# Rescheduling the span accumulation, degree sums, segment-maximum steps and incoming-weight sums of the two-layer GNN kernel

A Trainium2 kernel in raw Bass, reviewed for correctness before it was run.

## The reference

~~~python
import numpy as np
import jax
import jax.numpy as jnp
def _softmax(x, axis=-1):
    return jax.nn.softmax(x, axis=axis)
def _gelu(x):
    return jax.nn.gelu(x, approximate=True)
def _silu(x):
    return jax.nn.silu(x)
def _sigmoid(x):
    return jax.nn.sigmoid(x)
def _layernorm(x, axis=-1, eps=1e-05):
    m = jnp.mean(x, axis=axis, keepdims=True)
    v = jnp.var(x, axis=axis, keepdims=True)
    return (x - m) / jnp.sqrt(v + eps)
def _scatter_add(tgt, idx, src, axis=0):
    return tgt.at[idx].add(src)
def _segment_sum(src, seg, n):
    return jax.ops.segment_sum(src, seg, n)
kernel_name = 'mk_gnn_preln_d2_gnn_r32_e559c8'
def setup_inputs(seed: int=0):
    np.random.seed(seed)
    _w = jnp.asarray
    def _rec_inputs():
        import jax
        import jax.numpy as jnp
        _gk = jax.random.key(seed)
        x = -0.0003929 + 0.9999 * jax.random.normal(jax.random.fold_in(_gk, 1), (512, 1024), jnp.float32)
        src = jax.random.randint(jax.random.fold_in(_gk, 2), (8192,), 0, 512, jnp.int32)
        dst = jax.random.randint(jax.random.fold_in(_gk, 3), (8192,), 0, 512, jnp.int32)
        _o = jnp.argsort(dst, stable=True)
        src = src[_o]
        dst = dst[_o]
        edge_weight = jax.random.uniform(jax.random.fold_in(_gk, 12), (8192,), jnp.float32, 0.0, 0.999994)
        return (x, src, dst, edge_weight)
    x, src, dst, edge_weight = _rec_inputs()
    def _L0_gnn_setup():
        import jax, jax.numpy as jnp
        import numpy as np
        NH, NO = (128, 384)
        N = NH + NO
        E_HH, E_OO, E_HO = (256, 1280, 512)
        E = E_HH + E_OO + E_HO
        D = 1024
        key = jax.random.key(seed)
        ks = jax.random.split(key, 12)
        w = lambda k, s: jax.random.normal(k, s, jnp.float32) * 0.02
        return {'n_f': jax.random.normal(ks[0], (N, D), jnp.float32), 'W_hh': w(ks[1], (2 * D, D)), 'b_hh': jnp.zeros((D,), jnp.float32), 'W_oo': w(ks[2], (2 * D, D)), 'b_oo': jnp.zeros((D,), jnp.float32), 'W_ho': w(ks[3], (2 * D, D)), 'b_ho': jnp.zeros((D,), jnp.float32), 'W_a': w(ks[4], (D, 1)), 'b_a': jnp.zeros((1,), jnp.float32), 'W_hn': w(ks[5], (2 * D, D)), 'b_hn': jnp.zeros((D,), jnp.float32), 'W_on': w(ks[6], (2 * D, D)), 'b_on': jnp.zeros((D,), jnp.float32), 'edge_src': jax.random.randint(ks[7], (E,), 0, N, jnp.int32), 'edge_dst': jax.random.randint(ks[8], (E,), 0, N, jnp.int32)}
    _L0_gnn_all = _L0_gnn_setup()
    _L0_gnn_in = {k: v for k, v in _L0_gnn_all.items() if k in ('W_hh', 'b_hh', 'W_oo', 'b_oo', 'W_ho', 'b_ho', 'W_a', 'b_a', 'W_hn', 'b_hn', 'W_on', 'b_on')}
    del _L0_gnn_all
    def _L1_gnn_setup():
        import jax, jax.numpy as jnp
        import numpy as np
        N_NODES = 512
        N_EDGES = 4096
        D = 1024
        key = jax.random.key(seed)
        k_x, k_w, k_W, k_s, k_d = jax.random.split(key, 5)
        x = jax.random.normal(k_x, (N_NODES, D), dtype=jnp.float32)
        edge_w = jax.random.uniform(k_w, (N_EDGES,), dtype=jnp.float32)
        W = jax.random.normal(k_W, (D, D), dtype=jnp.float32) * (1.0 / np.sqrt(D))
        b = jnp.zeros((D,), dtype=jnp.float32)
        src = jax.random.randint(k_s, (N_EDGES,), 0, N_NODES)
        dst = jax.random.randint(k_d, (N_EDGES,), 0, N_NODES)
        return {'x': x, 'edge_w': edge_w, 'W': W, 'b': b, 'src': src, 'dst': dst}
    _L1_gnn_all = _L1_gnn_setup()
    _L1_gnn_in = {k: v for k, v in _L1_gnn_all.items() if k in ('W', 'b')}
    del _L1_gnn_all
    return {'x': x, 'src': src, 'dst': dst, 'edge_weight': edge_weight, 'L0_gnn_W_hh': _L0_gnn_in['W_hh'], 'L0_gnn_b_hh': _L0_gnn_in['b_hh'], 'L0_gnn_W_oo': _L0_gnn_in['W_oo'], 'L0_gnn_b_oo': _L0_gnn_in['b_oo'], 'L0_gnn_W_ho': _L0_gnn_in['W_ho'], 'L0_gnn_b_ho': _L0_gnn_in['b_ho'], 'L0_gnn_W_a': _L0_gnn_in['W_a'], 'L0_gnn_b_a': _L0_gnn_in['b_a'], 'L0_gnn_W_hn': _L0_gnn_in['W_hn'], 'L0_gnn_b_hn': _L0_gnn_in['b_hn'], 'L0_gnn_W_on': _L0_gnn_in['W_on'], 'L0_gnn_b_on': _L0_gnn_in['b_on'], 'L1_gnn_W': _L1_gnn_in['W'], 'L1_gnn_b': _L1_gnn_in['b']}
def reference(x, src, dst, edge_weight, L0_gnn_W_hh, L0_gnn_b_hh, L0_gnn_W_oo, L0_gnn_b_oo, L0_gnn_W_ho, L0_gnn_b_ho, L0_gnn_W_a, L0_gnn_b_a, L0_gnn_W_hn, L0_gnn_b_hn, L0_gnn_W_on, L0_gnn_b_on, L1_gnn_W, L1_gnn_b):
    import jax
    import jax.numpy as jnp
    def _L0_gnn_ref(n_f, W_hh, b_hh, W_oo, b_oo, W_ho, b_ho, W_a, b_a, W_hn, b_hn, W_on, b_on, edge_src, edge_dst):
        import jax, jax.numpy as jnp
        import numpy as np
        NH, NO = (128, 384)
        N = NH + NO
        E_HH, E_OO, E_HO = (256, 1280, 512)
        E = E_HH + E_OO + E_HO
        D = 1024
        feat = jnp.concatenate([n_f[edge_src], n_f[edge_dst]], axis=1)
        e_hh = jax.nn.relu(feat[:E_HH] @ W_hh + b_hh)
        e_oo = jax.nn.relu(feat[E_HH:E_HH + E_OO] @ W_oo + b_oo)
        e_ho = jax.nn.relu(feat[E_HH + E_OO:] @ W_ho + b_ho)
        e_f = jnp.concatenate([e_hh, e_oo, e_ho], axis=0)
        logit = (e_f @ W_a + b_a)[:, 0]
        m = jax.lax.stop_gradient(jax.ops.segment_max(logit, edge_dst, num_segments=N))
        ex = jnp.exp(logit - m[edge_dst])
        den = jax.ops.segment_sum(ex, edge_dst, num_segments=N)
        alpha = ex / den[edge_dst]
        z_f = jax.ops.segment_sum(alpha[:, None] * n_f[edge_src], edge_dst, num_segments=N)
        nf2 = jnp.concatenate([n_f, z_f], axis=1)
        h_new = jax.nn.relu(nf2[:NH] @ W_hn + b_hn)
        o_new = jax.nn.relu(nf2[NH:] @ W_on + b_on)
        return jnp.concatenate([h_new, o_new], axis=0)
    def _L1_gnn_ref(x, edge_w, W, b, src, dst):
        import jax, jax.numpy as jnp
        import numpy as np
        N_NODES = 512
        N_EDGES = 4096
        D = 1024
        n = x.shape[0]
        ones = jnp.ones_like(edge_w)
        w_out = jax.ops.segment_sum(edge_w, src, num_segments=n)
        w_in = jax.ops.segment_sum(edge_w, dst, num_segments=n)
        c = edge_w * jax.lax.rsqrt(w_out[src] * w_in[dst])
        deg_out = jnp.clip(jax.ops.segment_sum(ones, src, num_segments=n), 1.0)
        deg_in = jnp.clip(jax.ops.segment_sum(ones, dst, num_segments=n), 1.0)
        xs = x * jax.lax.rsqrt(deg_out)[:, None]
        msg = xs[src] * c[:, None]
        agg = jax.ops.segment_sum(msg, dst, num_segments=n)
        agg = agg * jax.lax.rsqrt(deg_in)[:, None]
        return jax.nn.relu(agg @ W + b)
    h = jnp.maximum(_layernorm(x, axis=-1), 0.0)
    x = x + _L0_gnn_ref(h, L0_gnn_W_hh, L0_gnn_b_hh, L0_gnn_W_oo, L0_gnn_b_oo, L0_gnn_W_ho, L0_gnn_b_ho, L0_gnn_W_a, L0_gnn_b_a, L0_gnn_W_hn, L0_gnn_b_hn, L0_gnn_W_on, L0_gnn_b_on, src, dst)
    h = jnp.maximum(_layernorm(x, axis=-1), 0.0)
    x = x + _L1_gnn_ref(h, edge_weight, L1_gnn_W, L1_gnn_b, src, dst)
    return x
_drawn_inputs = setup_inputs
def setup_inputs(seed=0):
    import zlib
    import numpy as np
    out = dict(_drawn_inputs(seed))
    spreads = {'L0_gnn_b_hh': (0.0, 2.0),
     'L0_gnn_b_oo': (0.0, 2.0),
     'L0_gnn_b_ho': (0.0, 0.8),
     'L0_gnn_b_hn': (0.0, 0.1),
     'L0_gnn_b_on': (0.0, 0.1),
     'L1_gnn_b': (0.0, 0.1)}
    factors = {'edge_weight': 38.599,
     'L0_gnn_W_hh': 8.0,
     'L0_gnn_W_oo': 8.0,
     'L0_gnn_W_ho': 6.522,
     'L0_gnn_W_a': 6.174,
     'L1_gnn_W': 3.171}
    for name, (base, spread) in spreads.items():
        noise = np.random.default_rng([zlib.crc32(name.encode()), seed]).standard_normal(out[name].shape)
        drawn = base * np.exp(spread * noise) if base else spread * noise
        out[name] = jnp.asarray(drawn.astype(out[name].dtype))
    for name, factor in factors.items():
        out[name] = (out[name] * factor).astype(out[name].dtype)
    return out
~~~

## The kernel before

This version passed the check below.

Parts that the change does not touch are left out, as marked.

~~~python
from contextlib import ExitStack
import concourse.bass as bass
from concourse import mybir
from concourse.alu_op_type import AluOpType as ALU
ACT = mybir.ActivationFunctionType
AX = mybir.AxisListType
F32, F32R, BF16, F16 = mybir.dt.float32, mybir.dt.float32r, mybir.dt.bfloat16, mybir.dt.float16
F8, U8, I32 = mybir.dt.float8e4, mybir.dt.uint8, mybir.dt.int32
P = 128
EPS = 1e-5
TINY = 1e-30
BIG = float(2 ** 20)
MARK = 64.0
MARK_F8 = 2.0
SPAN = 40
GROUP = 8
TILE_HH, TILE_OO = 2, 12
BLOCK_H = 1
def tile_order(T):
    first = 16
    runs = [(0, first, T - first)]
    runs.append((T - first, TILE_OO, first - TILE_OO))
# ... lines 23 to 32 left out
def build(nc, x, src, dst, edge_w, W_hh, b_hh, W_oo, b_oo, W_ho, b_ho, W_a, b_a, W_hn, b_hn, W_on, b_on,
          W_1, b_1, out):
    N, D = x.shape
    E = src.shape[0]
    B, K, T = N // P, D // P, E // P
    H = D // 2
    CT = 8
    NC = T // CT
    CE = CT * P
    RUNS = tile_order(T)
    TE = T - TILE_HH
    kind_of = lambda i: 0 if i < T - TILE_OO else 1
    kinds = [(W_ho, b_ho), (W_oo, b_oo)]
    UNITS = 2 * len(kinds)
    C_TOP = K * UNITS
    C_HH = C_TOP + 2 * K
    C_BOT = C_HH + 2 * K
    C_L1 = C_BOT + 2 * K
    C_END = C_L1 + K
    RAW = range(2 * K, C_BOT)
# ... lines 53 to 69 left out
    with ExitStack() as ctx:
        place = [(nc.sbuf_base + 31) // 32 * 32]
        size = {F32: 4, F32R: 4, I32: 4, BF16: 2, F16: 2, U8: 1}
        def sb(name, shape, dt, over=None):
            n = size[dt]
            for d in shape[1:]:
# ... lines 76 to 82 left out
        def sem(name):
            return ctx.enter_context(nc.semaphore(name))
        banks = ctx.enter_context(nc.psum_tensor("banks", [P, 8 * H], F32))
        bank = [banks[:, i * H:(i + 1) * H] for i in range(8)]
        xf, at = sb("xf", [P, B, D], F32)
        STAGE = 8
        stage, _ = sb("stage", [P, STAGE, H], F32, over=at)
        SLOTS = 4
# ... lines 91 to 103 left out
        ROWS, REPS = 5, 6
# ... lines 105 to 110 left out
        SPANS = -(-N // SPAN)
# ... lines 112 to 138 left out
        WORDS = -(-SPANS // 2)
# ... lines 140 to 162 left out
        deg_out, _ = sb("deg_out", [P, B], F32)
        wsum, _ = sb("wsum", [P, B], F32)
        sums, _ = sb("sums", [P, B, 4], F32)
        den, _ = sb("den", [P, B], F32)
# ... lines 167 to 173 left out
        table = [[nc.dram_tensor(f"table{k}{s}", [N, D], F32, kind="Internal").ap() for s in range(2)]
                 for k in range(3)]
        h_row = nc.dram_tensor("h_row", [N, D], F32, kind="Internal").ap()
        lift_row = nc.dram_tensor("lift_row", [NC, CT, P], F32, kind="Internal").ap()
# ... lines 178 to 182 left out
        w_in = [sem(f"w_in{s}") for s in range(SLOTS)]
        stored = [sem(f"stored{s}") for s in range(STAGE)]
        row_in = [sem(f"row_in{s}") for s in range(ROWS)]
        hi_done = sem("hi_done"); lo_done = sem("lo_done"); chunk_used = sem("chunk_used")
        bank_done = sem("bank_done"); evac = sem("evac")
        consts = sem("consts"); own = sem("dve_step"); consts2 = sem("pool_consts_own")
        idsf_ready = sem("idsf_ready"); ones_ready = sem("ones_ready"); ids_kept = sem("ids_kept"); idsT_ready = sem("idsT_ready"); ids_ready = sem("ids_ready")
        var_ready = sem("var_ready"); rstd_ready = sem("rstd_ready")
        h_pre = sem("h_pre"); h_ready = sem("h_ready"); hT_ready = sem("hT_ready")
        fT_hi_done = sem("fT_hi_done"); fT_lo_done = sem("fT_lo_done")
        member_done = sem("member_done"); count_done = sem("count_done"); edge_done = sem("edge_done")
        lift_ready = sem("lift_ready"); lift_out = sem("lift_out"); last_out = sem("last_out"); lift_in = sem("lift_in"); max_done = sem("max_done")
        span_ready = sem("span_ready"); span_full = sem("span_full"); span_out = sem("span_out"); folded = sem("folded"); deg_done = sem("deg_done"); src_made = sem("src_made"); own_act = sem("act_step");
        sums_out = sem("sums_out"); wsum_done = sem("wsum_done"); wsum_kept = sem("wsum_kept"); den_done = sem("den_done"); den_kept = sem("den_kept"); rden_ready = sem("rden_ready"); fdst_ready = sem("fdst_ready"); adjwT_ready = sem("adjwT_ready")
        wsum_ready = sem("wsum_ready"); wdeg_ready = sem("wdeg_ready"); fac_ready = sem("fac_ready")
        mpart_ready = sem("mpart_ready"); me_done = sem("me_done"); arg_ready = sem("arg_ready"); ex_ready = sem("ex_ready")
        adjT_hi_done = sem("adjT_hi_done"); adjT_lo_done = sem("adjT_lo_done")
        hn_hi_done = sem("hn_hi_done"); hn_lo_done = sem("hn_lo_done")
        z_done = sem("z_done"); x_again = sem("x_again")
        x2_step = sem("x2_step"); t_ready = sem("t_ready"); out_ready = sem("out_ready")
        out_stored = sem("out_stored")
        TOP, HH, BOT, L1 = UNITS, UNITS + 1, UNITS + 2, UNITS + 3
        first_chunk = {TOP: C_TOP, HH: C_HH, BOT: C_BOT, L1: C_L1}
        done_before = {TOP: 7 * UNITS, HH: 7 * UNITS + 6, BOT: 7 * UNITS + 9, L1: 7 * UNITS + 15}
        def bank_ready(eng, unit, j):
# ... lines 208 to 222 left out
        EDGES_BY = [0] * C_BOT
# ... lines 224 to 228 left out
            elif c < 36:
                n = 20 + 2 * (c - 31)
            elif c < 44:
                n = 28 + 13 * (c - 35) // 8
            elif c < 52:
                n = 41 + 5 * (c - 43) // 8
            else:
                n = 46 + 16 * (c - 51) // 12
            EDGES_BY[c] = n
        LIFT_AFTER = (24, 28, 33, 38, 43, 53, 59)
        SEND_AFTER = (25, 29, 34, 39, 44, 54, 60)
        FETCH_AFTER = (26, 30, 35, 40, 45, 55, 61)
        MAX_AFTER = (27, 32, 37, 42, 47, 57)
        LAST_MAX, ME_PE, ME_DVE, PARTS, EXP = 4, 7, 9, 11, 7
        FIRST_SRC, EARLY_SRC = 17, 3 * T // 8
        SRC_PAIRS = [*range(T // 4, T // 2), *range(T // 8, T // 4), *range(T // 8)]
        SP_LIFT = 7
        def send_lift(eng, c):
            eng.wait_ge(lift_ready, c + 1)
            for a in range(0, P, 32):
                eng.dma_start(lift_row[c, :, a:a + 32], liftT[a:a + CT, c % 2, :]).then_inc(
                    lift_out if c < NC - 1 else last_out, 16)
        def fetch_lift(eng, c):
            eng.wait_ge(*((lift_out, 16 * 4 * (c + 1)) if c < NC - 1 else (last_out, 16 * 4)))
            eng.wait_ge(count_done, 2 * B)
            if c >= 1:
# ... lines 255 to 264 left out
        AB = ((0, 0), (0, 1), (1, 0))
        fT, wS, hn, adjT = (fT_hi, fT_lo), (w_hi, w_lo), (hn_hi, hn_lo), (adjT_hi, adjT_lo)
        @block.sync
        def _(sp):
# ... lines 269 to 278 left out
            LEAD = 7
# ... lines 280 to 326 left out
        def _(pool):
            pool.memset(ident[:, :], 0.0).then_inc(consts2, 1)
            pool.iota(node_all[:, :], [[1, SPANS * SPAN]], base=0, channel_multiplier=0,
                      allow_small_or_imprecise_dtypes=True).then_inc(consts, 1)
            pool.iota(node_id[:, :], [[P, B]], base=0, channel_multiplier=1,
                      allow_small_or_imprecise_dtypes=True).then_inc(consts, 1)
            pool.memset(ones_f[:, :], 1.0).then_inc(consts, 1)
            pool.memset(zeros[:, :], 0.0).then_inc(consts, 1)
            pool.memset(nhalf[:, :], -0.5).then_inc(consts, 1)
            pool.memset(fold_m[:, :], 0.0).then_inc(consts2, 1)
            for p in range(3):
                pool.wait_ge(consts2, 2 + p)
                pool.affine_select(out=fold_m[:, :], in_=fold_m[:, :], compare_op=ALU.not_equal, fill=1.0, base=-p * SPAN,
                                   pattern=[[-1, SPAN]], channel_multiplier=1).then_inc(consts2, 1)
            pool.wait_ge(consts2, 5)
            pool.affine_select(out=ident[:, :], in_=ident[:, :], compare_op=ALU.not_equal, fill=1.0, base=0,
# ... lines 343 to 379 left out
        def _(act):
# ... lines 381 to 388 left out
            def hi(c):
                n = split_no(c)
                act.wait_ge(w_in[c % SLOTS], 16 * (c // SLOTS + 1))
                if n >= 4:
                    act.wait_ge(chunk_used, chunk_of(n - 4) + 1)
                act.activation(w_hi[:, n % 4, :], w_raw[:, c % SLOTS, :], ACT.Copy).then_inc(hi_done, 1)
            for a, arr in enumerate((src, dst, edge_w)):
                tgt = ids_row[:, a, :] if a < 2 else ids_rowf[:, a, :]
# ... lines 397 to 408 left out
            act.activation(ids_f[:, :, :], bank[K - 1][:, 0:3 * T].rearrange("p (a t) -> p a t", a=3), ACT.Copy
                           ).then_inc(ids_kept, 1)
            act.activation(tile_row[:, :], bank[K - 1][0:1, 3 * T:5 * T], ACT.Copy).then_inc(ids_kept, 1)
            for f in range(K):
                act.wait_ge(hT_ready, f + 1)
                act.activation(fT_hi[:, f, :], bank[f][:, :], ACT.Copy).then_inc(fT_hi_done, 1)
            hi(2)
            for c in range(REPS):
                dst_rep_load(c)
            hi(3)
            def evacuate(u):
                if u == 0:
                    act.wait_ge(h_out, 16)
                for j in range(8):
                    e = 8 * u + j
                    bank_ready(act, u, j)
                    if e >= STAGE:
                        act.wait_ge(stored[e % STAGE], 16 * (e // STAGE))
                    act.activation(stage[:, e % STAGE, :], bank[j][:, :], ACT.Copy).then_inc(evac, 1)
            def count_nodes(half, b):
                act.wait_ge(member_done, (half + 1) * NC // 2)
                if half or b:
                    act.wait_ge(count_done, half * B + b)
                act.activation(tally[:, :], member[:, b, half * (E // 2):(half + 1) * (E // 2)], ACT.Copy,
                               accum_out=count[:, b, half:half + 1]).then_inc(count_done, 1)
            def keep_edges(side):
                for g in range(K // 2):
                    act.wait_ge(hhT_ready, side * (K // 2) + g + 1)
                    act.activation(fT_raw[:, 2 * g:2 * g + 2, side * 2 * P:(side + 1) * 2 * P],
                                   bank[4 + g].rearrange("p (f e) -> p f e", f=2), ACT.Copy).then_inc(hh_raw_done, 1)
            def pick(n):
                pair = SRC_PAIRS[n]
                if n == 0:
                    act.wait_ge(chunk_used, 2 * K)
                else:
                    act.wait_ge(src_made, n)
                if pair == T // 8:
                    act.wait_ge(fT_raw_done, K // 2)
                if pair < T // 8:
                    act.wait_ge(chunk_used, C_HH + K + pair + 1)
                for r in range(2):
                    i = tile_at(2 * pair + r)
                    act.activation(pick_src[:, 2 * pair + r, :].bitcast(F16), node_no, ACT.Abs, bias=ids_f[:, 0, i:i + 1],
                                   scale=-1.0).then_inc(own_act, 1)
                act.wait_ge(own_act, 2 * n + 2)
                both = pick_src[:, 2 * pair:2 * pair + 2, :]
                act.activation(both, both.bitcast(F16), ACT.Relu, bias=ones_f[:, 0:1], scale=-1.0).then_inc(src_made, 1)
            def keep_span(n):
                act.wait_ge(span_full, n + 1)
                if n >= 2:
                    act.wait_ge(folded, n - 1)
                act.activation(span_sum[n % 2][0:3 * SPAN, :], bank[4 + n % 2][0:3 * SPAN, :], ACT.Copy).then_inc(span_out, 1)
            sends = {after: c for c, after in enumerate(SEND_AFTER)}
            fetches = {after: c for c, after in enumerate(FETCH_AFTER)}
            for c in range(4, C_BOT):
                if c == C_HH + 4:
                    act.wait_ge(chunk_used, C_HH)
                    keep_edges(0)
                if c == C_HH + 8:
                    keep_edges(1)
                if c == K + 3:
                    evacuate(0)
                if c not in RAW:
                    hi(c)
                if c == 11:
                    for r in range(REPS, NC):
                        act.wait_ge(member_done, r - REPS + 1)
                        dst_rep_load(r)
                if c == 3 * K + 3:
                    evacuate(2)
                if c in (15, 16, 17, 18):
                    count_nodes(0, c - 15)
                if c in (20, 21, 22, 23):
                    count_nodes(1, c - 20)
                if FIRST_SRC <= c < FIRST_SRC + EARLY_SRC:
                    pick(c - FIRST_SRC)
                if c in sends:
                    send_lift(act, sends[c])
                if c in fetches:
                    fetch_lift(act, fetches[c])
            for pair in range(EARLY_SRC, T // 2):
                pick(pair)
            act.wait_ge(hh_logits, TILE_HH)
            for n in range(SPANS):
                keep_span(n)
                if n == EXP:
                    act.wait_ge(arg_ready, 1)
                    act.activation(ex[:, :], me[:, :], ACT.Exp, scale=-1.0).then_inc(ex_ready, 1)
                    act.wait_ge(deg_done, 1)
                    act.activation(sums[:, :, :], bank[6][:, 0:4 * B].rearrange("p (b k) -> p b k", k=4), ACT.Copy).then_inc(sums_out, 1)
            act.wait_ge(folded, SPANS)
            for s in range(B):
                act.activation(adjwT[:, s, :], bank[s][:, :], ACT.Copy).then_inc(adjwT_ready, 1)
            for n in range(SPANS):
                keep_span(SPANS + n)
                if n % 2 == 1 and n < 2 * B:
                    if n == 1:
                        act.wait_ge(h_back, 16)
                    b = n // 2
                    act.activation(hn_hi[:, b, :], hf[:, b, :], ACT.Copy).then_inc(hn_hi_done, 1)
            act.wait_ge(folded, 2 * SPANS)
            for s in range(B):
                act.activation(adjT_hi[:, s, :], bank[s][:, :], ACT.Copy).then_inc(adjT_hi_done, 1)
            for c in range(C_BOT, C_BOT + 4):
                hi(c)
            for f in range(K):
                act.wait_ge(z_done, f + 1)
                act.activation(fT_hi[:, f, :], bank[f][:, :], ACT.Copy).then_inc(fT_hi_done, 1)
            for c in range(C_BOT + 4, C_L1):
                hi(c)
            act.wait_ge(adjwT_ready, B)
            act.wait_ge(den_done, 1)
            for s in range(B):
                act.activation(adjT_hi[:, s, :], adjwT[:, s, :], ACT.Copy).then_inc(adjT_hi_done, 1)
            for b in range(B):
                act.wait_ge(h_pre, B + b + 1)
# ... lines 525 to 527 left out
            for f in range(K):
                act.wait_ge(z_done, K + f + 1)
                act.activation(fT_hi[:, f, :], bank[f][:, :], ACT.Copy).then_inc(fT_hi_done, 1)
            for c in range(C_L1 + 4, C_END):
                hi(c)
        @block.vector
        def _(dve):
# ... lines 535 to 542 left out
            def dst_loads(c):
# ... lines 544 to 547 left out
                return total
            def norm_stats(blocks, arrived=None):
                for b in blocks:
                    if arrived is not None:
# ... lines 552 to 564 left out
            def first_stats(b):
                norm_stats((b,), x_in)
                dve.tensor_scalar(veps[:, b:b + 1], mv[:, b, 1:2], EPS, None, ALU.add).then_inc(var_ready, 1)
            def first_norm(b):
                dve.wait_ge(rstd_ready, b + 1)
# ... lines 570 to 601 left out
            def span_words():
                reach, other = in_reach
                lo_end, hi_end, first, last, extra, code = (span_row[:, k, 0:SPANS] for k in range(6))
                def each(v):
                    return v[:, :, None].broadcast_to([1, SPANS, T])
                def tiles(v):
                    return v[:, None, :].broadcast_to([1, SPANS, T])
                for i0, t0, n in RUNS:
# ... lines 610 to 639 left out
            def lift_chunk(c):
# ... lines 641 to 648 left out
                dve.transpose(liftT[:, c % 2, :], lifted[:, c % 2, :]).then_inc(lift_ready, 1)
            def chunk_max(c):
                dve.wait_ge(lift_in, 16 * (c + 1))
                for b in range(B):
# ... lines 653 to 668 left out
            span_words()
            dve.tensor_copy(ones_r[:, :], ones_f[:, 0:1].broadcast_to([P, 4])).then_inc(ones_ready, 1)
            split3(w_col, ids_f[:, 2, :])
            for i0, t0, n in RUNS:
# ... lines 673 to 691 left out
            for c in range(4, C_BOT):
# ... lines 693 to 720 left out
                if c in maxes:
                    chunk_max(maxes[c])
            def spread(n, col):
                sp, slot = n % SPANS, n % 2
                if n >= 2:
                    dve.wait_ge(span_full, n - 1)
                first, extra = span_code(dve, words, sp)
                nodes = node_all[:, sp * SPAN:(sp + 1) * SPAN]
                with dve.Fori(0, extra + 1) as i:
                    q, at_pick = group_at(dve, first, i), group_at(dve, 0, i)
                    dve.tensor_tensor(pick_dst[slot][:, bass.ds(at_pick, GROUP), 2, :],
                                      nodes[:, None, :].broadcast_to([P, GROUP, SPAN]),
                                      dst_q[:, bass.ds(q, GROUP), None].broadcast_to([P, GROUP, SPAN]), ALU.is_equal)
                step(dve.memset(span_end[:, 2 * n:2 * n + 1], 0.0))
                with dve.Fori(0, extra + 1) as i:
                    q, at_pick = group_at(dve, first, i), group_at(dve, 0, i)
                    picks = pick_dst[slot][:, bass.ds(at_pick, GROUP), :, :]
                    dve.tensor_tensor(picks, pick_dst[slot][:, bass.ds(at_pick, GROUP), 2:3, :].broadcast_to([P, GROUP, 3, SPAN]),
                                      col[:, bass.ds(q, GROUP), 1:4, None].broadcast_to([P, GROUP, 3, SPAN]), ALU.mult)
                dve.memset(span_end[:, 2 * n + 1:2 * n + 2], 0.0).then_inc(span_ready, 1)
            spread(0, w_col)
            dve.wait_ge(bias_in[0], 48)
            for r in range(TILE_HH):
                for n in range(2):
                    bank_ready(dve, HH, 2 * r + n)
                    ins = dve.tensor_tensor(h_edge[:, 0, r, n * H:(n + 1) * H], bank[2 * r + n][:, :],
                                            bias[:, 0, n * H:(n + 1) * H], ALU.add)
                step(ins)
                dve.scalar_tensor_tensor(h_edge[:, 0, r, :], h_edge[:, 0, r, :], 0.0, wa_rep[:, :], ALU.max, ALU.mult,
                                         accum_out=logit[:, TE + r:TE + r + 1]).then_inc(hh_logits, 1)
            lift_chunk(NC - 1)
            chunk_max(NC - 2)
            def maxima():
                dve.wait_ge(max_done, B * NC)
                step(dve.tensor_reduce(mx[:, :], cmax[:, :, :], AX.X, ALU.max))
                left = mx
                for k in range(3):
                    ins = dve.tensor_copy(mpart[:, :, k], left[:, :])
                    if k == 2:
                        ins.then_inc(mpart_ready, 1)
                    else:
                        step(ins)
                        step(dve.tensor_tensor(mrest[:, :], left[:, :], mpart[:, :, k], ALU.subtract))
                        left = mrest
            def exponents():
# ... lines 766 to 768 left out
                dve.tensor_tensor(me[:, :], rest[:, :], lb[:, :], ALU.subtract).then_inc(arg_ready, 1)
            for n in range(1, SPANS):
                spread(n, w_col)
                if n == LAST_MAX:
                    chunk_max(NC - 1)
                    maxima()
                if n == ME_DVE:
                    exponents()
                if n == PARTS:
                    dve.wait_ge(ex_ready, 1)
                    split3(e_col, ex[:, :])
            for n in range(SPANS):
                spread(SPANS + n, e_col)
                if n % 2 == 0 and 4 <= n < 4 + 2 * B:
                    b = n // 2 - 2
                    dve.wait_ge(hn_hi_done, b + 1)
                    dve.tensor_tensor(hn_lo[:, b, :], hf[:, b, :], hn_hi[:, b, :].bitcast(F32), ALU.subtract
                                      ).then_inc(hn_lo_done, 1)
            def out_sums():
                dve.wait_ge(sums_out, 1)
                step(dve.tensor_scalar(deg_out[:, :], sums[:, :, 0], 1.0, None, ALU.max))
                step(dve.tensor_reduce(mrest[:, :], sums[:, :, 1:4], AX.X, ALU.add))
                step(dve.tensor_scalar(mrest[:, :], mrest[:, :], TINY, None, ALU.max))
                dve.tensor_tensor(w_out[:, :], mrest[:, :], deg_out[:, :], ALU.mult).then_inc(wdeg_ready, 1)
            def in_sums():
                dve.wait_ge(wsum_kept, 1)
                step(dve.tensor_scalar(wsum[:, :], wsum[:, :], TINY, None, ALU.max))
                step(dve.tensor_scalar(deg_in[:, :], deg_in[:, :], 1.0 / MARK, 1.0, ALU.mult, ALU.max))
                dve.tensor_tensor(wsum[:, :], wsum[:, :], deg_in[:, :], ALU.mult).then_inc(wsum_ready, 1)
            def exp_sums():
                dve.wait_ge(den_done, 1)
                dve.tensor_scalar(den[:, :], bank[7][:, 0:4 * B:4], TINY, None, ALU.max).then_inc(den_kept, 1)
                dve.wait_ge(den_kept, 1)
                dve.reciprocal(rden[:, :], den[:, :]).then_inc(rden_ready, 1)
            def low_of(dst_t, s, psum, hi_t, hi_sem, hi_n, done):
                dve.wait_ge(hi_sem, hi_n)
                dve.tensor_tensor(dst_t[:, s, :], psum, hi_t[:, s, :].bitcast(F32), ALU.subtract).then_inc(done, 1)
            for s in range(B):
                low_of(adjT_lo, s, bank[s][:, :], adjT_hi, adjT_hi_done, s + 1, adjT_lo_done)
                if s == 0:
                    dve.wait_ge(wsum_done, 1)
                    dve.tensor_copy(wsum[:, :], bank[7][:, 0:B]).then_inc(wsum_kept, 1)
            for c in range(C_BOT, C_BOT + 4):
                lo(c)
            out_sums()
            in_sums()
            for f in range(K):
                low_of(fT_lo, f, bank[f][:, :], fT_hi, fT_hi_done, K + f + 1, fT_lo_done)
            for c in range(C_BOT + 4, C_L1 - 4):
                lo(c)
                if c == C_BOT + K + 2:
                    exp_sums()
            dve.wait_ge(x_again, 16 * B)
            dve.wait_ge(fac_ready, 1)
            dve.wait_ge(rden_ready, 1)
            def second_x(m):
                for n in range(2):
                    j, a, z = 2 * m + n, n * H, (n + 1) * H
# ... lines 827 to 829 left out
                    dve.scalar_tensor_tensor(xf[:, m, a:z], xf[:, m, a:z], 0.0, hf[:, m, a:z], ALU.max,
                                             ALU.add).then_inc(x2_step, 1)
                dve.wait_ge(x2_step, 2 * m + 2)
                norm_stats((m,))
            def root(m):
                dve.tensor_scalar(veps[:, :], mv[:, :, 1], EPS, None, ALU.add).then_inc(var_ready, 1)
            def second_h(m):
                dve.wait_ge(rstd_ready, B + 1 + m)
                step(dve.tensor_tensor(rstd[:, m:m + 1], rstd[:, m:m + 1], f_src[:, m:m + 1], ALU.mult))
                dve.tensor_scalar(hf[:, m, :], xf[:, m, :], mv[:, m, 0:1], rstd[:, m:m + 1], ALU.subtract,
                                  ALU.mult).then_inc(h_pre, 1)
            def second_h_lo(m):
                dve.wait_ge(hn_hi_done, B + m + 1)
                dve.scalar_tensor_tensor(hn_lo[:, m, :], hf[:, m, :], 0.0, hn_hi[:, m, :].bitcast(F32), ALU.max,
                                         ALU.subtract).then_inc(hn_lo_done, 1)
            second_x(0)
            root(0)
            for c in range(C_L1 - 4, C_L1):
                lo(c)
            for s in range(B):
                low_of(adjT_lo, s, adjwT[:, s, :], adjT_hi, adjT_hi_done, B + s + 1, adjT_lo_done)
            second_h(0)
            for m in range(1, B):
                second_x(m)
                root(m)
                second_h_lo(m - 1)
                second_h(m)
            second_h_lo(B - 1)
            for c in range(C_L1, C_L1 + 4):
                lo(c)
            for f in range(K):
                low_of(fT_lo, f, bank[f][:, :], fT_hi, fT_hi_done, 2 * K + f + 1, fT_lo_done)
            for c in range(C_L1 + 4, C_END):
                lo(c)
            dve.wait_ge(bias_in[1], 48)
            dve.wait_ge(fdst_ready, 1)
            for j in range(8):
                m, n = j // 2, j % 2
                a, z = n * H, (n + 1) * H
                bank_ready(dve, L1, j)
                step(dve.scalar_tensor_tensor(out_stage[:, j, :], bank[j][:, :], f_dst[:, m:m + 1], bias[:, 1, a:z],
# ... lines 871 to 874 left out
        def _(pe):
# ... lines 876 to 892 left out
            ins.then_inc(hT_ready, 1)
            def chunk(c, k, slot, banks, evac_wait, first=None, keep=False):
                pe.wait_ge(lo_done, split_no(c) + 1)
                for j in banks:
                    if first is not None and k == 0:
                        pe.wait_ge(fT_lo_done, first + j + 1)
                    if keep and k == 0 and j == 7:
                        pe.wait_ge(den_kept, 1)
                    if k == 0 and evac_wait is not None:
                        pe.wait_ge(evac, evac_wait + (j + 1))
                    m, n = j // 2, j % 2
# ... lines 904 to 910 left out
            ALL = range(8)
# ... lines 912 to 950 left out
            for k in range(2 * K):
                if k == K - 2:
                    transpose_edges(1)
                side, c = k // K, C_HH + k
                pe.wait_ge(hh_raw_done, side * (K // 2) + (k % K) // 2 + 1)
                pe.wait_ge(w_in[c % SLOTS], 16 * (c // SLOTS + 1))
                for j in range(2 * TILE_HH):
                    r, n = j // 2, j % 2
                    ins = pe.matmul(bank[j][:, :], fT_raw[:, k % K, (2 * side + r) * P:(2 * side + r + 1) * P],
                                    w_raw[:, c % SLOTS, n * H:(n + 1) * H], start=(k == 0), stop=(k == 2 * K - 1))
                    if k == 2 * K - 1 and j < 2 * TILE_HH - 1:
                        ins.then_inc(bank_done, 1)
                ins.then_inc(chunk_used, 1)
            def degrees():
                regions = bank[6][:, 0:4 * B]
                pe.matmul(regions, zeros[:, :], node_no[:, 0:4 * B], start=True, stop=True)
                for q in range(T):
                    for s in range(B):
                        pe.matmul(bank[6][:, 4 * s:4 * s + 4], pick_src[:, q, s * P:(s + 1) * P], w_col[:, q, :],
                                  start=False, stop=True, skip_group_check=True)
                pe.matmul(regions, zeros[:, :], node_no[:, 0:4 * B], start=False, stop=True,
                          skip_group_check=True).then_inc(deg_done, 1)
            def add_span(n):
                sp, slot, rows3 = n % SPANS, n % 2, slice(0, 3 * SPAN)
                out_bank = bank[4 + n % 2]
                first, extra = span_code(pe, words, sp)
                if n >= 2:
                    pe.wait_ge(span_out, n - 1)
                pe.matmul(out_bank[rows3, :], zeros[:, rows3], node_no, start=True, stop=True)
                pe.wait_ge(span_ready, n + 1)
                with pe.Fori(0, extra + 1) as i:
                    q, at_pick = group_at(pe, first, i), group_at(pe, 0, i)
                    for j in range(GROUP):
                        pe.matmul(out_bank[rows3, :], pick_dst[slot][:, bass.ds(at_pick + j, 1), :, :],
                                  pick_src[:, bass.ds(q + j, 1), :], start=False, stop=True, skip_group_check=True)
                pe.matmul(out_bank[rows3, 0:B], zeros[:, rows3], node_no[:, 0:B], start=False, stop=True,
                          skip_group_check=True).then_inc(span_full, 1)
            def fold_span(n):
                sp = n % SPANS
                pe.wait_ge(span_out, n + 1)
                if n == 0:
                    pe.wait_ge(hh_logits, TILE_HH)
                if n == SPANS:
                    pe.wait_ge(adjwT_ready, B)
                for s in range(B):
                    ins = pe.matmul(bank[s][:, sp * SPAN:sp * SPAN + width(sp)],
                                    span_sum[n % 2][0:3 * SPAN, s * P:(s + 1) * P], fold_m[:, 0:width(sp)],
                                    start=True, stop=True)
                ins.then_inc(folded, 1)
            def node_maxima():
                pe.wait_ge(mpart_ready, 1)
                for t in range(T):
                    for b in range(B):
                        ins = pe.matmul(bank[7][:, 3 * t:3 * t + 3], member[:, b, t * P:(t + 1) * P].bitcast(F8),
                                        mpart[:, b, :], start=(b == 0), stop=(b == B - 1))
                ins.then_inc(me_done, 1)
            pe.wait_ge(words_ready, 1)
            words = [pe.value_load(pair_word[0:1, q:q + 1], min_val=0, max_val=512 ** 2 - 1) for q in range(WORDS)]
            pe.wait_ge(hh_raw_done, K)
            pe.wait_ge(src_made, T // 2)
            degrees()
            for n in range(2 * SPANS):
                add_span(n)
                if n:
                    fold_span(n - 1)
                if n == ME_PE:
                    node_maxima()
            fold_span(2 * SPANS - 1)
            for m in range(B):
                for s in range(B):
                    ins = pe.matmul(bank[7][:, m:m + 1], adjwT[:, s, m * P:(m + 1) * P], ones_f[:, 0:1],
                                    start=(s == 0), stop=(s == B - 1))
            ins.then_inc(wsum_done, 1)
            def features(order, n_adj, n_hn, first_layer):
                for i, s in enumerate(order):
                    pe.wait_ge(adjT_lo_done, n_adj + (s + 1 if i == 0 or n_adj == 0 else B))
                    pe.wait_ge(hn_lo_done, n_hn + i + 1)
                    for f in range(K):
                        if i == 0 and first_layer and f == K - 1:
                            pe.wait_ge(wsum_kept, 1)
                        if i == 0 and first_layer and f < B:
                            pe.wait_ge(adjT_lo_done, f + 1)
                        if i == 0 and not first_layer:
                            pe.wait_ge(x2_step, f + 1)
                        for p, (a, b) in enumerate(AB):
                            ins = pe.matmul(bank[f][:, :], hn[a][:, s, f * P:(f + 1) * P], adjT[b][:, s, :],
                                            start=(i == 0 and p == 0), stop=(i == B - 1 and p == 2))
                        if i == B - 1:
                            ins.then_inc(z_done, 1)
            def products(c0, blocks, first=None, keep=False):
                banks = range(2 * blocks[0], 2 * blocks[-1] + 2)
                for k in range(K // 2):
                    chunk(c0 + k, k, k % 4, banks, None, first, keep)
                for m in blocks:
                    for k in range(K // 2, K):
                        if m == blocks[0]:
                            pe.wait_ge(lo_done, split_no(c0 + k) + 1)
                        for n in range(2):
                            for p, (a, b) in enumerate(AB):
                                ins = pe.matmul(bank[2 * m + n][:, :], fT[a][:, k, m * P:(m + 1) * P],
                                                wS[b][:, k % 4, n * H:(n + 1) * H],
                                                start=False, stop=(k == K - 1 and p == 2))
                            if k == K - 1 and 2 * m + n != banks[-1]:
                                ins.then_inc(bank_done, 1)
                        if m == blocks[-1]:
                            ins.then_inc(chunk_used, 1)
            features(range(B), 0, 0, True)
            for k in range(K):
                pe.wait_ge(fT_lo_done, K + max(k + 1, 2))
                chunk(C_BOT + k, k, k % 4, range(2), None)
            pe.wait_ge(ones_ready, 1)
            for m in range(B):
                for s in range(B):
                    for a in range(2):
                        ins = pe.matmul(bank[7][:, 4 * m:4 * m + 4], adjT[a][:, s, m * P:(m + 1) * P], ones_r[:, :],
                                        start=(s == 0 and a == 0), stop=(s == B - 1 and a == 1))
            ins.then_inc(den_done, 1)
            products(C_BOT + K, range(BLOCK_H, B), keep=True)
            pe.wait_ge(adjT_lo_done, 2 * B)
            features(range(B), B, B, False)
            products(C_L1, range(B), 2 * K)
_INS = ["x", "src", "dst", "edge_weight", "L0_gnn_W_hh", "L0_gnn_b_hh", "L0_gnn_W_oo", "L0_gnn_b_oo", "L0_gnn_W_ho",
        "L0_gnn_b_ho", "L0_gnn_W_a", "L0_gnn_b_a", "L0_gnn_W_hn", "L0_gnn_b_hn", "L0_gnn_W_on", "L0_gnn_b_on",
        "L1_gnn_W", "L1_gnn_b"]
def kernel(**inputs):
    import numpy as _np
    import concourse.bacc as _bacc
    from concourse import mybir as _mybir
    from concourse.bass_utils import run_bass_kernel_spmd as _run
    nc = _bacc.Bacc("TRN2", target_bir_lowering=False, num_devices=1)
    arrays, args = {}, []
    for name in _INS:
        a = _np.ascontiguousarray(inputs[name])
        arrays[f"in_{name}_dram"] = a
        args.append(nc.dram_tensor(f"in_{name}_dram", a.shape, _mybir.dt.from_np(a.dtype), kind="ExternalInput").ap())
    out = nc.dram_tensor("out_0_dram", inputs["x"].shape, _mybir.dt.float32, kind="ExternalOutput").ap()
# ... lines 1087 to 1090 left out
~~~

## The change

The change takes work off the tensor engine's path through the 26 spans. The scalar engine zeroes banks 4 and 5 ahead of each span in place of a full-width zero matmul. The degree products split into an early part that needs only the first 24 picks and a late part at span 3. The maxima, exponents and their splits move to earlier spans. The column sums of `adjwT` move to just before the second layer, through bank 0, because `f_dst` is needed only at the output.

~~~diff
--- before.py
+++ after.py
@@ -191,9 +191,9 @@
         h_pre = sem("h_pre"); h_ready = sem("h_ready"); hT_ready = sem("hT_ready")
         fT_hi_done = sem("fT_hi_done"); fT_lo_done = sem("fT_lo_done")
         member_done = sem("member_done"); count_done = sem("count_done"); edge_done = sem("edge_done")
         lift_ready = sem("lift_ready"); lift_out = sem("lift_out"); last_out = sem("last_out"); lift_in = sem("lift_in"); max_done = sem("max_done")
-        span_ready = sem("span_ready"); span_full = sem("span_full"); span_out = sem("span_out"); folded = sem("folded"); deg_done = sem("deg_done"); src_made = sem("src_made"); own_act = sem("act_step");
+        span_ready = sem("span_ready"); span_full = sem("span_full"); span_out = sem("span_out"); bank_clear = sem("bank_clear"); folded = sem("folded"); deg_done = sem("deg_done"); src_made = sem("src_made"); own_act = sem("act_step");
         sums_out = sem("sums_out"); wsum_done = sem("wsum_done"); wsum_kept = sem("wsum_kept"); den_done = sem("den_done"); den_kept = sem("den_kept"); rden_ready = sem("rden_ready"); fdst_ready = sem("fdst_ready"); adjwT_ready = sem("adjwT_ready")
         wsum_ready = sem("wsum_ready"); wdeg_ready = sem("wdeg_ready"); fac_ready = sem("fac_ready")
         mpart_ready = sem("mpart_ready"); me_done = sem("me_done"); arg_ready = sem("arg_ready"); ex_ready = sem("ex_ready")
         adjT_hi_done = sem("adjT_hi_done"); adjT_lo_done = sem("adjT_lo_done")
@@ -237,10 +237,10 @@
             EDGES_BY[c] = n
         LIFT_AFTER = (24, 28, 33, 38, 43, 53, 59)
         SEND_AFTER = (25, 29, 34, 39, 44, 54, 60)
         FETCH_AFTER = (26, 30, 35, 40, 45, 55, 61)
-        MAX_AFTER = (27, 32, 37, 42, 47, 57)
-        LAST_MAX, ME_PE, ME_DVE, PARTS, EXP = 4, 7, 9, 11, 7
+        MAX_AFTER = (27, 32, 37, 42, 47, 57, 62)
+        LAST_MAX, ME_PE, ME_DVE, PARTS, EXP = 3, 3, 5, 7, 3
         FIRST_SRC, EARLY_SRC = 17, 3 * T // 8
         SRC_PAIRS = [*range(T // 4, T // 2), *range(T // 8, T // 4), *range(T // 8)]
         SP_LIFT = 7
         def send_lift(eng, c):
@@ -457,16 +457,24 @@
                 act.wait_ge(span_full, n + 1)
                 if n >= 2:
                     act.wait_ge(folded, n - 1)
                 act.activation(span_sum[n % 2][0:3 * SPAN, :], bank[4 + n % 2][0:3 * SPAN, :], ACT.Copy).then_inc(span_out, 1)
+                if n + 2 < 2 * SPANS:
+                    act.wait_ge(span_out, n + 1)
+                    clear_bank(n + 2)
+            def clear_bank(n):
+                act.activation(bank[4 + n % 2][0:3 * SPAN, :].rearrange("p (a c) -> p a c", c=P),
+                               zeros[0:3 * SPAN, None, :].broadcast_to([3 * SPAN, N // P, P]), ACT.Copy).then_inc(bank_clear, 1)
             sends = {after: c for c, after in enumerate(SEND_AFTER)}
             fetches = {after: c for c, after in enumerate(FETCH_AFTER)}
             for c in range(4, C_BOT):
                 if c == C_HH + 4:
                     act.wait_ge(chunk_used, C_HH)
                     keep_edges(0)
                 if c == C_HH + 8:
                     keep_edges(1)
+                    for n in range(2):
+                        clear_bank(n)
                 if c == K + 3:
                     evacuate(0)
                 if c not in RAW:
                     hi(c)
@@ -748,9 +756,8 @@
                 step(ins)
                 dve.scalar_tensor_tensor(h_edge[:, 0, r, :], h_edge[:, 0, r, :], 0.0, wa_rep[:, :], ALU.max, ALU.mult,
                                          accum_out=logit[:, TE + r:TE + r + 1]).then_inc(hh_logits, 1)
             lift_chunk(NC - 1)
-            chunk_max(NC - 2)
             def maxima():
                 dve.wait_ge(max_done, B * NC)
                 step(dve.tensor_reduce(mx[:, :], cmax[:, :, :], AX.X, ALU.max))
                 left = mx
@@ -804,15 +811,11 @@
                 dve.wait_ge(hi_sem, hi_n)
                 dve.tensor_tensor(dst_t[:, s, :], psum, hi_t[:, s, :].bitcast(F32), ALU.subtract).then_inc(done, 1)
             for s in range(B):
                 low_of(adjT_lo, s, bank[s][:, :], adjT_hi, adjT_hi_done, s + 1, adjT_lo_done)
-                if s == 0:
-                    dve.wait_ge(wsum_done, 1)
-                    dve.tensor_copy(wsum[:, :], bank[7][:, 0:B]).then_inc(wsum_kept, 1)
             for c in range(C_BOT, C_BOT + 4):
                 lo(c)
             out_sums()
-            in_sums()
             for f in range(K):
                 low_of(fT_lo, f, bank[f][:, :], fT_hi, fT_hi_done, K + f + 1, fT_lo_done)
             for c in range(C_BOT + 4, C_L1 - 4):
                 lo(c)
@@ -847,15 +850,18 @@
             for c in range(C_L1 - 4, C_L1):
                 lo(c)
             for s in range(B):
                 low_of(adjT_lo, s, adjwT[:, s, :], adjT_hi, adjT_hi_done, B + s + 1, adjT_lo_done)
+            dve.wait_ge(wsum_done, 1)
+            dve.tensor_copy(wsum[:, :], bank[0][:, 0:B]).then_inc(wsum_kept, 1)
             second_h(0)
             for m in range(1, B):
                 second_x(m)
                 root(m)
                 second_h_lo(m - 1)
                 second_h(m)
             second_h_lo(B - 1)
+            in_sums()
             for c in range(C_L1, C_L1 + 4):
                 lo(c)
             for f in range(K):
                 low_of(fT_lo, f, bank[f][:, :], fT_hi, fT_hi_done, 2 * K + f + 1, fT_lo_done)
@@ -960,24 +966,24 @@
                                     w_raw[:, c % SLOTS, n * H:(n + 1) * H], start=(k == 0), stop=(k == 2 * K - 1))
                     if k == 2 * K - 1 and j < 2 * TILE_HH - 1:
                         ins.then_inc(bank_done, 1)
                 ins.then_inc(chunk_used, 1)
-            def degrees():
+            def degrees(tiles, opens=False, closes=False):
                 regions = bank[6][:, 0:4 * B]
-                pe.matmul(regions, zeros[:, :], node_no[:, 0:4 * B], start=True, stop=True)
-                for q in range(T):
+                if opens:
+                    pe.matmul(regions, zeros[:, :], node_no[:, 0:4 * B], start=True, stop=True)
+                for q in tiles:
                     for s in range(B):
                         pe.matmul(bank[6][:, 4 * s:4 * s + 4], pick_src[:, q, s * P:(s + 1) * P], w_col[:, q, :],
                                   start=False, stop=True, skip_group_check=True)
-                pe.matmul(regions, zeros[:, :], node_no[:, 0:4 * B], start=False, stop=True,
-                          skip_group_check=True).then_inc(deg_done, 1)
+                if closes:
+                    pe.matmul(regions, zeros[:, :], node_no[:, 0:4 * B], start=False, stop=True,
+                              skip_group_check=True).then_inc(deg_done, 1)
             def add_span(n):
                 sp, slot, rows3 = n % SPANS, n % 2, slice(0, 3 * SPAN)
                 out_bank = bank[4 + n % 2]
                 first, extra = span_code(pe, words, sp)
-                if n >= 2:
-                    pe.wait_ge(span_out, n - 1)
-                pe.matmul(out_bank[rows3, :], zeros[:, rows3], node_no, start=True, stop=True)
+                pe.wait_ge(bank_clear, n + 1)
                 pe.wait_ge(span_ready, n + 1)
                 with pe.Fori(0, extra + 1) as i:
                     q, at_pick = group_at(pe, first, i), group_at(pe, 0, i)
                     for j in range(GROUP):
@@ -1006,28 +1012,26 @@
                 ins.then_inc(me_done, 1)
             pe.wait_ge(words_ready, 1)
             words = [pe.value_load(pair_word[0:1, q:q + 1], min_val=0, max_val=512 ** 2 - 1) for q in range(WORDS)]
             pe.wait_ge(hh_raw_done, K)
+            pe.wait_ge(src_made, EARLY_SRC)
+            degrees(range(T // 4, T), opens=True)
             pe.wait_ge(src_made, T // 2)
-            degrees()
             for n in range(2 * SPANS):
                 add_span(n)
                 if n:
                     fold_span(n - 1)
                 if n == ME_PE:
+                    degrees(range(T // 4), closes=True)
+                if n == ME_PE:
                     node_maxima()
             fold_span(2 * SPANS - 1)
-            for m in range(B):
-                for s in range(B):
-                    ins = pe.matmul(bank[7][:, m:m + 1], adjwT[:, s, m * P:(m + 1) * P], ones_f[:, 0:1],
-                                    start=(s == 0), stop=(s == B - 1))
-            ins.then_inc(wsum_done, 1)
             def features(order, n_adj, n_hn, first_layer):
                 for i, s in enumerate(order):
                     pe.wait_ge(adjT_lo_done, n_adj + (s + 1 if i == 0 or n_adj == 0 else B))
                     pe.wait_ge(hn_lo_done, n_hn + i + 1)
                     for f in range(K):
-                        if i == 0 and first_layer and f == K - 1:
+                        if i == 0 and not first_layer and f == 0:
                             pe.wait_ge(wsum_kept, 1)
                         if i == 0 and first_layer and f < B:
                             pe.wait_ge(adjT_lo_done, f + 1)
                         if i == 0 and not first_layer:
@@ -1065,8 +1069,14 @@
                         ins = pe.matmul(bank[7][:, 4 * m:4 * m + 4], adjT[a][:, s, m * P:(m + 1) * P], ones_r[:, :],
                                         start=(s == 0 and a == 0), stop=(s == B - 1 and a == 1))
             ins.then_inc(den_done, 1)
             products(C_BOT + K, range(BLOCK_H, B), keep=True)
+            pe.wait_ge(x2_step, 1)
+            for m in range(B):
+                for s in range(B):
+                    ins = pe.matmul(bank[0][:, m:m + 1], adjwT[:, s, m * P:(m + 1) * P], ones_f[:, 0:1],
+                                    start=(s == 0), stop=(s == B - 1))
+            ins.then_inc(wsum_done, 1)
             pe.wait_ge(adjT_lo_done, 2 * B)
             features(range(B), B, B, False)
             products(C_L1, range(B), 2 * K)
 _INS = ["x", "src", "dst", "edge_weight", "L0_gnn_W_hh", "L0_gnn_b_hh", "L0_gnn_W_oo", "L0_gnn_b_oo", "L0_gnn_W_ho",
~~~

## The check

The check is the build for the chip, then a run in the instruction-level simulator with its race detector on. The run must end, and the outputs must be finite and agree with the reference within bounds. The ways it can end:

A. it passes
B. a data race: two accesses to the same memory (SBUF, PSUM or DRAM) that nothing orders, a PSUM bank conflict among them
C. a semaphore race: a wait that different increments can meet, or an increment or clear that is not ordered with a wait and can change what the wait sees
D. deadlock or hang: instructions wait on each other for ever, whether the build finds the cycle, the simulator stops, or the run times out
E. NaN or inf turns up in an output or on the way
F. wrong values: finite, but they differ from the reference by more than the check allows
G. a read of memory that was never written or still holds another tile's data, or an access out of bounds
H. the build refuses the kernel: no space, an operand or instruction that the hardware rules do not allow, or a check of the builder such as low-precision accumulation
I. the chip stops the program with an error

## The review, before the run

**Banks 4 and 5.** `add_span` no longer opens with a `start=True` matmul. Every product is `start=False` on a bank that ACT has zeroed. The Trainium skill's PSUM page says ACT writes leave the written-bits alone and that zero is the one safe seed. A set bit adds to 0 and a clear bit overwrites. Every product covers the same 120 rows and 512 columns, and `extra + 1` gives at least one trip. The products carry `skip_group_check=True`.

**`bank_clear` counts.** Two clears follow `keep_edges(1)`. `keep_span(n)` adds one for n = 0..23, so there are 26 in order. `pe.wait_ge(bank_clear, n + 1)` therefore means clear n has landed. Clear n+2 follows `span_full >= n+1` and ACT's own `span_out >= n+1`. That also covers the removed `span_out` wait on PE.

**First two clears.** PE's side-1 transposes of banks 4 and 5 are ordered by `hhT_ready`. The HH matmuls use banks 0 to 3. ACT's own reads of banks 4 and 5 in `keep_edges(1)` precede the clears only by program order, while `keep_span` adds a wait for the same pattern. ACT is a strict FIFO and this is a read before a write, so the data should be right. A strict detector could still object.

**Clear operand.** `zeros` must have 128 columns, since it is the stationary operand for a 128-partition output. The broadcast to [120, 4, 128] matches the rearranged bank. The output is fp32. The zeros memset precedes the identity build that the transposes depend on.

**Degrees.** `SRC_PAIRS[0:24]` is pairs 16..31 and then 8..15, which are tiles 16..63. This matches `range(T // 4, T)` after `src_made >= 24`. Tiles 0..15 follow `src_made >= 32`. Bank 6 sees no other `start=True` between the halves: spans use banks 4 and 5, folds use 0 to 3, and `node_maxima` uses 7. `hh_raw_done >= 8` frees bank 6 first.

**Cycle check around span 3.**
- ACT finishes `keep_span(3)` and clear 5, then waits for `arg_ready`.
- DVE reaches `exponents` after `spread(5)`, which needs `span_full >= 4`. It then needs `me_done`.
- PE issues `node_maxima` at n = 3, after `mpart_ready` from DVE's step 3.
- PE can run `add_span(5)` on clear 5, and waits at `fold_span(4)` until ACT resumes.
- `deg_done` is sent before `me_done`. There is no cycle.

**Maxima.** `chunk_max(6)` moves to DVE step 62, after ACT's fetch at 61, its send at 60 and DVE's lift at 59. By step 59 `EDGES_BY` is 56, exactly seven chunks. Chunk 7 still comes last.

**Incoming sums in bank 0.** PE waits `x2_step >= 1`, so DVE has consumed bank 0. PE then writes four columns and signals `wsum_done`. DVE has already run `lo(76..79)` and the second `adjT_lo` before waiting, so the preceding `products` can finish. `features` waits for `wsum_kept` at f = 0 before reopening bank 0. `adjwT` is still live, since the second layer is built from it. In the first layer, bank 7 needs no replacement wait: `adjT_lo` follows `exponents` in DVE order.

**Least trusted place.** `in_sums()` now runs after all four `second_h` calls, and these wait for `rstd_ready`. If the engine that makes `rstd` waits for `wsum_ready` before the second-layer roots, everything stops. DVE's earlier wait on `fac_ready` carries the same risk if that depends on `wsum_ready`. Those lines are not shown. The separate `fdst_ready`, waited on only at the output, suggests that `f_dst` can come late, but does not settle its place in the queue.

**Numerics.** Operands and products stay the same. The degree order changes: tiles 16..63 are now added before tiles 0..15.

Chances: A 52%, B 18%, C 2%, D 18%, E 2%, F 3%, G 2%, H 2%, I 1%.

Forecast: A.

## The result

The version failed with a data race.

~~~text
RaceCondition: Single-core race (core 0)
WRITE(banks) without proper synchronization with prior op READ(banks) which is Activation instruction #183, but this WRITE is only synchronized with Activation instructions through #177.
Prior Instruction I-1266 : ACT Activation wait:S[hhT_ready]>=5 out=[dt.float32@fT_raw_54_set+256:[[4096, 128], [512, 2], [1, 256]]] in=[dt.float32@banks_set+2048:[[4096, 128], [1, 512]], 0, 1, 0] func=ActivationFunctionType.Copy  update:S[hh_raw_done]++1
Current Instruction I-1273 : ACT Activation out=[dt.float32@banks_set+2048:[[4096, 120], [1, 512]]] in=[dt.bfloat16@zeros_87_set:[[128, 120], [0, 4], [1, 128]], 0, 1, 0] func=ActivationFunctionType.Copy  update:S[bank_clear]++1
~~~

## The repair

A later version passed the same check. Against the failing version:

~~~diff
--- before.py
+++ after.py
@@ -466,18 +466,19 @@
                                zeros[0:3 * SPAN, None, :].broadcast_to([3 * SPAN, N // P, P]), ACT.Copy).then_inc(bank_clear, 1)
             sends = {after: c for c, after in enumerate(SEND_AFTER)}
             fetches = {after: c for c, after in enumerate(FETCH_AFTER)}
             for c in range(4, C_BOT):
                 if c == C_HH + 4:
                     act.wait_ge(chunk_used, C_HH)
                     keep_edges(0)
                 if c == C_HH + 8:
                     keep_edges(1)
+                    act.wait_ge(hh_raw_done, K)
                     for n in range(2):
                         clear_bank(n)
                 if c == K + 3:
                     evacuate(0)
                 if c not in RAW:
                     hi(c)
                 if c == 11:
                     for r in range(REPS, NC):
                         act.wait_ge(member_done, r - REPS + 1)
~~~

## Why

The fault lies where an existing piece and a new one meet at `c == C_HH + 8`. `keep_edges(1)` copies banks 4 to 7 into `fT_raw`, and the new lines follow it directly: `for n in range(2):` and `clear_bank(n)`. Each clear writes 120 rows of `bank[4 + n % 2]`. No wait stands between the copies and the clears.

The tool's operands identify both sides. D is 1024, so K is 8 and `K // 2` is 4. In `keep_edges(1)` with g = 0, the wait is `hhT_ready >= 1*4 + 0 + 1 = 5`, as printed for I-1266. Its input is `bank[4]`, which starts at element 4 * 512 = 2048 of `banks`. Its output starts at column 2 * 128 = 256 of `fT_raw`. I-1273 writes 120 partitions at the same offset, reads the broadcast `zeros`, and increments `bank_clear`. It is the first clear, `clear_bank(0)`.

I-1266 signals its completion through `hh_raw_done`. No ACT wait on that semaphore before the clear appears in the lines shown. What ACT had already waited for covered its own instructions only through #177, and the read is #183. The detector did not take ACT's program order as ordering here, so it reports a write that may come before the read has finished.

Before the change, the first write of each span to banks 4 and 5 was the `start=True` zero matmul in `add_span`, on PE. PE reaches it after `pe.wait_ge(hh_raw_done, K)`, which covers all eight copies. The change gave the opening write to ACT, and that wait stayed on PE. There it no longer protects the first two clears, which ACT issues on its own. The other 24 clears do not have the gap, because `keep_span` has `act.wait_ge(span_out, n + 1)` between its own read and the clear.

The repair is one line, `act.wait_ge(hh_raw_done, K)`, between `keep_edges(1)` and the clears. Each `keep_edges` call adds four, so the eighth increment comes from the last copy of the second call. The wait therefore covers the reads of banks 4 and 5, and those of 6 and 7 as well. It cannot block for ever, as the increments come from copies that ACT has already issued. It supplies a real completion order and does not merely silence the report. By the counts, waiting for 6 would cover banks 4 and 5 (not run).

Nothing else changed in the repair. The split degree sums, the earlier maxima and exponents, the incoming sums in bank 0, the later `in_sums()` and the clear in `keep_span` all passed unchanged, so they have no part in the failure.

The evidence does not show which earlier wait brought ACT to #177. It also does not show a separate report for bank 5: its copy and clear have the same gap in the code, but the tool stopped at bank 4.

## On a chip

Nothing shown measures a ScalarE write after its own earlier PSUM read. The Trainium skill's PSUM page describes the ScalarE queue as strict FIFO, and three more copies stand between the read of bank 4 and its clear, so damage on a chip looks unlikely. That is inference from the page and the code, with no chip run behind it, and the semaphore wait is what would guarantee the order.

## The review in hindsight

The review found the right place and chose another letter. It wrote that the reads in `keep_edges(1)` "precede the clears only by program order", then closed the point with "ACT is a strict FIFO and this is a read before a write, so the data should be right." It added "A strict detector could still object" and gave B 18%.

What it left unsettled was whether the check's race detector accepts program order on ACT, and it forecast a pass all the same. The code already showed the convention. `count_nodes` waits on ACT's own `count_done` before it overwrites `tally`. The changed `keep_span` puts `act.wait_ge(span_out, n + 1)` between ACT's read of a bank and ACT's clear of it. The review noted that second wait and did not ask why the first two clears lacked one.

Asking what had ordered the old opening matmul would have pointed to the missing wait: `pe.wait_ge(hh_raw_done, K)`, which had no counterpart on ACT in the lines shown.

The place it called least trusted, the later `in_sums()`, was sound: the repaired version passes with it unchanged. The review's arguments on `bank_clear`, the degree split and bank 0 agree with that pass.

## What to carry to other kernels

When a write moves from one engine to another, list every wait that stood before it on the old engine and, for each one that covers an earlier access to the same memory, find its counterpart before the write on the new engine. Finding itself behind the earlier access in the same queue did not satisfy this race detector: a read and a later overwrite by ACT needed a wait that covers the read's completion. When a loop body carries such a wait, check that the prologue that primes the first buffers carries it too.
